# A change to a kernel

A Trainium2 kernel in Tile for eight cores. Each change is traced through the code before it is run; then its result is given, and at the end why.

## The inputs

From the reference program:

~~~python
kernel_name = 'mk_macaron_d1_jaxref_r4_f051a0'
~~~

The reference program's inputs, by name, type and shape, before any split over the cores:

~~~text
L0_attn_x: bfloat16 [1, 2048, 512]
L0_attn_wq: bfloat16 [512, 512]
L0_attn_wk: bfloat16 [512, 128]
L0_attn_wv: bfloat16 [512, 128]
L0_attn_wo: bfloat16 [512, 512]
L0_ffn_router_w: bfloat16 [8, 512]
L0_ffn_w1: bfloat16 [8, 512, 256]
L0_ffn_w2: bfloat16 [8, 512, 256]
L0_ffn_w3: bfloat16 [8, 256, 512]
~~~

## The kernel

This version passes the check below.

~~~python
import math
import ml_dtypes
import numpy as np
from concourse import bass, mybir
F = mybir.dt.float32
B = mybir.dt.bfloat16
AF = mybir.ActivationFunctionType
AL = mybir.AluOpType
ENG = mybir.EngineType
T, D, QH, KVH, HD, G = 2048, 512, 16, 4, 32, 4
NE, DFF = 8, 256
NC_ = 8
TOK = T // NC_
P = 128
GROUPS = [list(range(8))]
EPS = 1e-5
SAFE = 60.0
def input_shard_spec():
    return {}
def _tables():
    freqs = 1.0 / 10000.0 ** (np.arange(0, HD, 2, dtype=np.float32) / HD)
    t = np.arange(T, dtype=np.float32)
    ang = t[:, None] * freqs[None, :]
    cos = np.tile(np.cos(ang), (1, 2))
    sin = np.tile(np.sin(ang), (1, 2))
    cs = np.zeros((NC_, P, 2 * TOK + 17), np.float32)
    for c in range(NC_):
        tok = 8 * np.arange(TOK) + c
        cs[c, :, :TOK] = np.tile(cos[tok].T, (4, 1))
        cs[c, :, TOK:2 * TOK] = np.tile(sin[tok].T, (4, 1))
        p = np.arange(P)
        tk = 8 * (p % 16) + p // 16
        tq = 8 * np.arange(16) + c
        cs[c, :, 2 * TOK:-1] = (tk[:, None] <= tq[None, :])
        cs[c, :, -1] = c
    rot = np.zeros((P, 2 * P + 4), np.float32)
    rot[:, :P] = np.eye(P)
    for g in range(4):
        for d in range(16):
            rot[g * 32 + d + 16, P + g * 32 + d] = -1.0
            rot[g * 32 + d, P + g * 32 + d + 16] = 1.0
        rot[g * 32:g * 32 + 32, 2 * P + g] = 1.0
    bf = ml_dtypes.bfloat16
    return cs.astype(bf), rot.astype(bf)
def kernel(tc, ins, outs):
    nc = tc.nc
    out = outs[0]
    x = ins["L0_attn_x"]
    cs_np, rot_np = _tables()
    cs_d = nc.inline_tensor(cs_np, name="rope_mask_tables")
    rot_d = nc.inline_tensor(rot_np, name="rot_ident")
    pid = nc.sync.partition_id()
    from contextlib import ExitStack
    with ExitStack() as es:
        cst = es.enter_context(tc.sbuf_pool(name="cst", bufs=1))
        wk_ = es.enter_context(tc.sbuf_pool(name="wrk", bufs=2))
        gd = es.enter_context(tc.sbuf_pool(name="gd", bufs=1))
        ps = es.enter_context(tc.psum_pool(name="ps", bufs=1))
        xr = x[0].rearrange("(j r) d -> r j d", r=NC_)
        xin = [cst.tile([P, D], B, name=f"xin{t}") for t in range(2)]
        w1 = [cst.tile([P, 4, DFF], B, name=f"w1_{e}") for e in range(NE)]
        w2 = [cst.tile([P, 4, DFF], B, name=f"w2_{e}") for e in range(NE)]
        w3 = [cst.tile([P, 2, D], B, name=f"w3_{e}") for e in range(NE)]
        src = [(w1, "L0_ffn_w1"), (w2, "L0_ffn_w2"), (w3, "L0_ffn_w3")]
        def load_w(eng, i, e):
            tl, nm = src[i]
            eng.dma_start(out=tl[e][:], in_=ins[nm][e].rearrange("(k p) f -> p k f", p=P))
        ri = cst.tile([P, 2 * P + 4], B, name="ri")
        rw = cst.tile([NE, D], B, name="rw")
        load_w(nc.scalar, 0, 0)
        nc.scalar.dma_start(out=ri[:], in_=rot_d[:, :])
        nc.scalar.dma_start(out=rw[:], in_=ins["L0_ffn_router_w"][:, :])
        for t in range(2):
            nc.sync.dma_start(out=xin[t][:], in_=xr[bass.ds(pid, 1), t * P:(t + 1) * P, :].rearrange("o p d -> (o p) d"))
        load_w(nc.sync, 1, 0)
        for e in range(1, NE + 2):
            for i in range(2 if e < NE else 0):
                load_w(nc.sync, i, e)
            if e >= 2:
                load_w(nc.sync, 2, e - 2)
        wk = cst.tile([P, 4, P], B, name="wk")
        nc.sync.dma_start(out=wk[:], in_=ins["L0_attn_wk"].rearrange("(p k) f -> p k f", p=P))
        wv = cst.tile([P, 4, P], B, name="wv")
        nc.sync.dma_start(out=wv[:], in_=ins["L0_attn_wv"].rearrange("(p k) f -> p k f", p=P))
        cs = cst.tile([P, 2 * TOK + 17], B, name="cs")
        nc.sync.dma_start(out=cs[:], in_=cs_d[bass.ds(pid, 1), :, :].rearrange("o p d -> (o p) d"))
        wq = cst.tile([P, 4, D], B, name="wq")
        nc.sync.dma_start(out=wq[:], in_=ins["L0_attn_wq"].rearrange("(p k) f -> p k f", p=P))
        wo = cst.tile([P, 4, D], B, name="wo")
        nc.sync.dma_start(out=wo[:], in_=ins["L0_attn_wo"].rearrange("(k p) f -> p k f", p=P))
        es.enter_context(tc.manual_schedule(engines={ENG.PE, ENG.Activation, ENG.DVE, ENG.Pool}))
        ident = ri[:, 0:P]
        rotm = ri[:, P:2 * P]
        gsum = ri[:, 2 * P:]
        mtile = lambda name, shape=(P, 512), dt=F: ps.tile(list(shape), dt, name=name, tag="m", bufs=2)
        nhalf = cst.tile([P, 1], F, name="nhalf")
        nc.gpsimd.memset(nhalf[:], -0.5)
        t8 = []
        for t in range(2):
            q_ = cst.tile([P, 8], F, name=f"t8_{t}")
            nc.vector.memset(q_[:], 3.0e38)
            t8.append(q_)
        warm = cst.tile([P, D], B, name="warm")
        nc.vector.memset(warm[:], 0.0)
        def keep_warm(n):
            wps = mtile("wps")
            for i in range(n):
                nc.tensor.matmul(wps[:], warm[:, 0:P], warm, start=True, stop=True)
        keep_warm(11)
        KTa = cst.tile([P, 2, 8, NC_, 16], B, name="KT")
        KT = [KTa[:, t] for t in range(2)]
        VW = KVH * (HD + 1) + KVH
        VAa = cst.tile([P, 2, 8, VW], B, name="VA")
        VA = [VAa[:, t] for t in range(2)]
        ev = [cst.tile([P, 2, NC_, 256], B, name=f"ev{t}") for t in range(2)]
        cc = es.enter_context(tc.collective(
            replica_groups=GROUPS, shared_outs=[a[:] for a in [KTa, VAa] + ev], sems=6))
        scopy, vcopy, pcopy = nc.scalar.copy, nc.vector.tensor_copy, nc.gpsimd.tensor_copy
        class Norm:
            def __init__(self, src):
                self.src = src
                self.mv = wk_.tile([P, 2], F, name="mv", tag="mv")
                self.ve = wk_.tile([P, 1], F, name="ve", tag="ve")
            def bn(self):
                self.st = wk_.tile([P, 6], F, name="st", tag="st")
                nc.vector.bn_stats(self.st[:], self.src)
                return self
            def aggr(self):
                nc.vector.bn_aggr(self.mv[:], self.st[:])
                nc.vector.tensor_scalar_add(self.ve[:], self.mv[:, 1:2], EPS)
                return self
            def stats(self):
                return self.bn().aggr()
            def rstd(self):
                self.rs = wk_.tile([P, 1], F, name="rs", tag="rs")
                nc.gpsimd.tensor_tensor(self.rs[:], self.ve[:], nhalf[:], op=AL.pow)
                return self
            def scale(self):
                self.xn = wk_.tile([P, D], B, name="xn", tag="xn")
                nc.vector.tensor_scalar(self.xn[:], self.src, self.mv[:, 0:1], self.rs[:], op0=AL.subtract, op1=AL.mult)
                return self
        def transpose_to(dst, xn, eng, eng2=None, strided=False):
            tp = mtile("tp", (P, 4, P), B)
            for k in range(4):
                nc.tensor.transpose(tp[:, k, :], xn[:, k::4] if strided else xn[:, k * P:(k + 1) * P], ident)
            if eng2:
                eng(dst[:, 0:2], tp[:, 0:2])
                eng2(dst[:, 2:4], tp[:, 2:4])
            else:
                eng(dst, tp[:])
        def router_logits(t, xnT):
            lg = mtile("lg", (P, NE))
            for k in range(4):
                nc.tensor.matmul(lg[:], xnT[:, k, :], rwT[:, k, :], start=(k == 0), stop=(k == 3))
            l = wk_.tile([P, NE], F, name="l", tag="l")
            nc.vector.tensor_copy(l[:], lg[:])
            return l
        def router_weights(t, l):
            m8 = wk_.tile([P, 8], F, name="m8", tag="m8")
            nc.vector.max(m8[:], l[:])
            mid = wk_.tile([P, 1], F, name="mid", tag="mid")
            nc.vector.tensor_scalar(mid[:], m8[:, 0:1], m8[:, 1:2], -0.5, op0=AL.add, op1=AL.mult)
            th = wk_.tile([P, NE], F, name="th", tag="th")
            nc.scalar.activation(th[:], l[:], AF.Tanh, bias=mid[:], scale=1.0)
            nc.vector.tensor_copy(t8[t][:, 0:2], m8[:, 0:2])
            r = wk_.tile([P, NE], F, name="r", tag="r")
            nc.vector.match_replace(r[:], t8[t][:], l[:], -3.0e38)
            sel = wk_.tile([P, NE], F, name="sel", tag="sel")
            nc.vector.tensor_tensor(sel[:], r[:], l[:], op=AL.not_equal)
            c0 = wk_.tile([P, NE], F, name="c0", tag="c0")
            nc.vector.scalar_tensor_tensor(c0[:], th[:], 1.0, sel[:], op0=AL.add, op1=AL.mult)
            c = wk_.tile([P, NE], B, name="c", tag="c")
            nc.vector.tensor_scalar(c[:], c0[:], 0.25, None, op0=AL.mult)
            return c
        def router_bcast(c, cb, eng, eng2=None):
            for h in range(2):
                cp = mtile("cp", (P, 4, P))
                for e in range(4):
                    nc.tensor.matmul(cp[:, e, :], c[:, 4 * h + e:4 * h + e + 1].to_broadcast([P, P]), ident, start=True, stop=True)
                (eng2 if h and eng2 else eng)(cb[:, 4 * h:4 * h + 4, :], cp[:])
        done = {}
        begun = set()
        class Expert:
            def __init__(self, e, xnT, cb, tag):
                n = self.n = P
                self.e, self.xnT, self.cb = e, xnT, cb
                if len(tag) == 2:
                    self.gv = [ps.tile([P, 2, n], F, name="gv", tag=k, bufs=2)[:] for k in tag]
                else:
                    gv = ps.tile([P, 2, 2, n], F, name="gv", tag=tag, bufs=2)
                    self.gv = [gv[:, i] for i in range(2)]
            def mms(self, i, w):
                for f in range(2):
                    for k in range(4):
                        nc.tensor.matmul(self.gv[i][:, f, :], w[:, k, f * P:(f + 1) * P], self.xnT[:, k, :], start=(k == 0), stop=(k == 3))
            def mm(self, i):
                self.mms(i, (w1, w2)[i][self.e])
                return self
            def project(self):
                return self.mm(0).mm(1).silu()
            def silu(self):
                return self.tanh().gate()
            def tanh(self):
                self.th = wk_.tile([P, 2, self.n], F, name="fth", tag="fth", bufs=3)
                nc.scalar.activation(self.th[:], self.gv[0], AF.Tanh, scale=0.5)
                return self
            def gate(self):
                self.u = wk_.tile([P, 2, self.n], B, name="fu", tag="fu", bufs=4)
                nc.vector.scalar_tensor_tensor(self.u[:], self.th[:], 1.0, self.gv[0], op0=AL.add, op1=AL.mult)
                return self
            def combine(self):
                return self.route(nc.vector).times_v()
            def route(self, eng):
                n = self.n
                self.uc = wk_.tile([P, 2, n], B, name="fuc", tag="fuc", bufs=3)
                eng.tensor_mul(self.uc[:], self.u[:], self.cb.unsqueeze(1).to_broadcast([P, 2, n]))
                return self
            def times_v(self):
                n = self.n
                self.h = wk_.tile([P, 2, n], B, name="fh", tag="fh", bufs=12)
                nc.vector.scalar_tensor_tensor(self.h[:], self.uc[:], 0.5, self.gv[1], op0=AL.mult, op1=AL.mult)
                return self
            def all(self):
                return self.project().combine()
            def down(self, accs):
                e, i = self.e, done.setdefault(id(accs), [0, accs])
                n = D // len(accs)
                for q, a in enumerate(accs):
                    self.down_part(a, slice(q * n, q * n + n), i[0], id(accs) in begun)
                i[0] += 1
            def down_part(self, a, c, i, begun=False):
                for f in range(2):
                    nc.tensor.matmul(a, self.h[:, f, :], w3[self.e][:, f, c], start=(i == 0 and f == 0 and not begun), stop=(i == NE - 1 and f == 1))
        def ptile(name, tag, bufs=2):
            return ps.tile([P, D], F, name=name, tag=tag, bufs=bufs)
        xnTj = [cst.tile([P, 4, P], B, name=f"xnTj{t}") for t in range(2)]
        cbj = [cst.tile([P, NE, P], B, name=f"cbj{t}") for t in range(2)]
        def ffn1(e, t, tag="s"):
            return Expert(e, xnTj[t][:], cbj[t][:, e, :], tag)
        n0, n1 = [Norm(xin[t][:]) for t in range(2)]
        n0.stats().rstd()
        n1.bn()
        n0.scale()
        n1.aggr().rstd()
        rwT = cst.tile([P, 4, NE], B, name="rwT")
        rps = mtile("rps", (P, 4, NE), B)
        for k in range(4):
            nc.tensor.transpose(rps[:, k, :], rw[:, k * P:(k + 1) * P], ri[0:NE, 0:NE])
        nc.scalar.copy(rwT[:], rps[:])
        transpose_to(xnTj[0][:], n0.xn, vcopy)
        n1.scale()
        l0 = router_logits(0, xnTj[0][:])
        c0 = router_weights(0, l0)
        queue = [ffn1(0, 0).mm(0)]
        transpose_to(xnTj[1][:], n1.xn, scopy)
        queue[0].mm(1).silu()
        queue.append(ffn1(1, 0).project())
        router_bcast(c0, cbj[0][:], vcopy, scopy)
        queue.append(ffn1(2, 0, "o").mm(0).mm(1))
        pd = []
        for kb in range(8):
            t_ = cst.tile([P, 4, 4, P], B, name=f"pd{kb}")
            if kb:
                nc.gpsimd.memset(t_[:, :, :, 0:16 * kb], 0.0)
            pd.append(t_)
        vb = [cst.tile([P, VW], B, name=f"vb{t}") for t in range(2)]
        vbh = [vb[t][:, 0:KVH * (HD + 1)].rearrange("p (g d) -> p g d", g=4) for t in range(2)]
        for t in range(2):
            nc.gpsimd.memset(vb[t][:], 1.0)
        one4 = cst.tile([4, P], B, name="one4")
        nc.gpsimd.memset(one4[:], 1.0)
        qza = cst.tile([P, 2, 4, 4, P], B, name="qz")
        qz = [qza[:, t] for t in range(2)]
        for t in range(2):
            nc.gpsimd.memset(qz[t], 0.0)
        x1 = [cst.tile([P, D], F, name=f"x1_{t}") for t in range(2)]
        xnT2 = [cst.tile([P, 4, P], B, name=f"xnT2_{t}") for t in range(2)]
        for ex in queue[:2]:
            ex.combine()
        queue[2].silu().combine()
        queue.append(ffn1(3, 0, "m").all())
        c1 = router_weights(1, router_logits(1, xnTj[1][:]))
        b0 = ffn1(0, 1, "o").project()
        acc1 = [[ptile(f"acc1{t}", "o")[:]] for t in range(2)]
        begun.add(id(acc1[0]))
        queue.append(ffn1(4, 0).all())
        nc.tensor.matmul(acc1[0][0], ident, xin[0][:], start=True, stop=False)
        queue.pop(0).down(acc1[0])
        queue.append(ffn1(5, 0).all())
        queue.pop(0).down(acc1[0])
        router_bcast(c1, cbj[1][:], scopy)
        queue.pop(0).down(acc1[0])
        bq = [b0.combine()]
        queue.pop(0).down(acc1[0])
        for e in range(6, NE):
            queue.append(ffn1(e, 0).all())
            queue.pop(0).down(acc1[0])
        bq.append(ffn1(1, 1).all())
        def ffn1_b(e, tag="s"):
            bq.append(ffn1(e, 1, tag).all())
            bq.pop(0).down(acc1[1])
        while queue:
            queue.pop(0).down(acc1[0])
        nA = Norm(acc1[0][0]).stats().rstd().scale()
        wkr = cst.tile([P, 4, KVH, 2, HD // 2], B, name="wkr")
        wkv = wk[:].rearrange("p k (g i d) -> p k g i d", g=4, i=2)
        for k in range(4):
            nc.gpsimd.tensor_scalar_mul(wkr[:, k, :, 0, :], wkv[:, k, :, 1, :], -1.0)
            nc.gpsimd.tensor_copy(wkr[:, k, :, 1, :], wkv[:, k, :, 0, :])
        ffn1_b(2)
        ffn1_b(3, "m")
        wqp = cst.tile([P, 4, 4, KVH, HD], B, name="wqp")
        for k in range(4):
            (scopy if k < 2 else nc.gpsimd.tensor_copy)(wqp[:, k, :, :, :], wq[:, k, :].rearrange("p (g h d) -> p h g d", g=4, h=4))
        kT = [cst.tile([P, P], B, name=f"kT{t}") for t in range(2)]
        qT = [cst.tile([P, 4, P], B, name=f"qT{t}") for t in range(2)]
        def cos_sin(t):
            return cs[:, t * P:(t + 1) * P], cs[:, TOK + t * P:TOK + (t + 1) * P]
        def kv(t):
            X = xnT2[t]
            cosb, sinb = cos_sin(t)
            pk = ps.tile([P, 3, P], F, name="pk", tag="m", bufs=2)
            for i in range(3):
                for k in range(4):
                    if i == 2:
                        nc.tensor.matmul(pk[:, 2, :], X[:, k, :], wv[:, k, :], start=(k == 0), stop=(k == 3))
                    else:
                        w = wk[:, k, :] if i == 0 else wkr[:, k].rearrange("p g i d -> p (g i d)")
                        nc.tensor.matmul(pk[:, i, :], w, X[:, k, :], start=(k == 0), stop=(k == 3))
            ka = wk_.tile([P, P], F, name="ka", tag="ka")
            kb_ = wk_.tile([P, P], F, name="kb", tag="kb")
            nc.vector.tensor_mul(ka[:], pk[:, 0, :], cosb)
            nc.vector.tensor_mul(kb_[:], pk[:, 1, :], sinb)
            nc.scalar.copy(vbh[t][:, :, 0:HD], pk[:, 2, :].rearrange("p (g d) -> p g d", g=4))
            nc.vector.tensor_add(kT[t][:], ka[:], kb_[:])
            box["n"] = cc.remote_dma_broadcast_einops(KT[t], kT[t][:], remote_sem=cc.sems[t], repeat="R p (k j) -> S p k R j", sizes={"k": 8})
            nc.vector.tensor_mul(k2[t][:], kT[t][:], kT[t][:])
        k2 = [cst.tile([P, P], B, name=f"k2_{t}") for t in range(2)]
        box = {}
        def v_send(t, eng):
            nps = mtile("nps", (P, 4))
            nc.tensor.matmul(nps[:], k2[t][:], gsum, start=True, stop=True)
            eng(vb[t][:, KVH * (HD + 1):], nps[:])
            n = box["n"] + cc.remote_dma_broadcast_einops(VA[t], vb[t][:], remote_sem=cc.sems[t], repeat="R (k j) f -> S (R j) k f", sizes={"k": 8})
            cc.wait_inc(cc.sems[t], n, acquire=[KT[t], VA[t]])
        def q_proj_part(t, pq, hs):
            for h in hs:
                for k in range(4):
                    nc.tensor.matmul(pq[:, h, :], wqp[:, k, h].rearrange("p g d -> p (g d)"), xnT2[t][:, k, :], start=(k == 0), stop=(k == 3))
        def q_copy(pq, eng):
            qb = wk_.tile([P, 4, P], B, name="qb", tag="qb", bufs=1)
            eng(qb[:], pq[:])
            return qb
        def q_proj(t, eng):
            pq = ps.tile([P, 4, P], F, name="pq", tag="m", bufs=2)
            q_proj_part(t, pq, range(4))
            return q_copy(pq, eng)
        def q_cos(t, qb, eng):
            a = wk_.tile([P, 4, P], B, name="ra", tag="ra", bufs=1)
            eng.tensor_mul(a[:], qb[:], cos_sin(t)[0].unsqueeze(1).to_broadcast([P, 4, P]))
            return a
        def q_rope(t, qb, a):
            sinb = cos_sin(t)[1]
            pr = ps.tile([P, 4, P], F, name="pr", tag="m", bufs=2)
            nc.tensor.matmul(pr[:], rotm, qb[:], start=True, stop=True)
            b_ = wk_.tile([P, 4, P], B, name="rb", tag="rb", bufs=1)
            nc.vector.tensor_mul(b_[:], pr[:], sinb.unsqueeze(1).to_broadcast([P, 4, P]))
            nc.vector.tensor_add(qT[t][:], a[:], b_[:])
        def q_spread(t, engs):
            for g in range(4):
                rows = slice(32 * g, 32 * g + 32)
                engs[g](qz[t][rows, g], qT[t][rows])
        qm = cst.tile([4, 2], F, name="qm")
        dg4 = cst.tile([4, 2, 4], B, name="dg4")
        qg = cst.tile([P, 2, KVH], F, name="qg")
        sb = cst.tile([P, 24], F, name="sb")
        fx = cst.tile([P, 24], F, name="fx")
        mx = cst.tile([P, 2], B, name="mx")
        safe = cst.tile([1, 2], mybir.dt.int32, name="safe")
        q2 = xnTj
        def q_squares(t, qb, eng):
            eng.tensor_mul(q2[t][:], qb[:], qb[:])
        def q_max(t):
            nq = mtile("nq", (4, D))
            nc.tensor.matmul(nq[:], gsum, q2[t][:], start=True, stop=True)
            nc.vector.tensor_reduce(qm[:, t:t + 1], nq[:], axis=mybir.AxisListType.X, op=AL.max)
            nc.vector.tensor_scalar(dg4[:, t], ident[0:4, 0:4], qm[:, t:t + 1], None, op0=AL.mult)
        def q_bcast(t):
            qp = mtile("qp", (P, 4))
            nc.tensor.matmul(qp[:], one4[:], dg4[:, t], start=True, stop=True)
            nc.vector.tensor_copy(qg[:, t], qp[:])
        def key_bounds(c, k, t):
            pr = wk_.tile([P, 8, KVH], F, name="kpr", tag="kpr")
            nc.vector.tensor_mul(pr[:], VA[k][:, :, KVH * (HD + 1):], qg[:, t].unsqueeze(1).to_broadcast([P, 8, KVH]))
            nc.vector.tensor_reduce(sb[:, c], pr[:], axis=mybir.AxisListType.X, op=AL.max)
            nc.vector.tensor_scalar(fx[:, c], sb[:, c], SAFE * SAFE * HD, 1.0 / math.sqrt(HD), op0=AL.is_le, op1=AL.mult)
        def bound_max(t):
            nc.vector.tensor_reduce(mx[:, t:t + 1], sb[:, 8 * t:8 + 16 * t], axis=mybir.AxisListType.X, op=AL.max)
        def bound(t):
            mp = mtile("mp", (1, P), B)
            nc.tensor.transpose(mp[:], mx[:, t:t + 1], ident)
            m2 = wk_.tile([1, 1], F, name="m2", tag="m2")
            nc.vector.tensor_reduce(m2[:], mp[:], axis=mybir.AxisListType.X, op=AL.max)
            nc.vector.tensor_scalar(safe[:, t:t + 1], m2[:], SAFE * SAFE * HD, None, op0=AL.is_le)
        def guard(t):
            ok = nc.values_load(safe[0:1, t:t + 1], min_val=0, max_val=1)
            with tc.If(ok < 1):
                guarded(t)
        def guarded(t):
            f1 = lambda name, n=1: gd.tile([P, n], F, name=name)
            ws = wk_.tile([P, 1024], F, name="gw", tag="pt", bufs=4)
            io, ss, thr = ws[:, 0:512], ws[:, 512:1024], f1("thr", 4)
            m, m1, rd, oa = f1("gm"), f1("gm1"), f1("grd"), f1("goa", HD + 1)
            neg, pp, pT = [pd[i][:].rearrange("p g h n -> p (g h n)")[:, 0:512] for i in (1, 2, 3)]
            nc.gpsimd.iota(io, pattern=[[128, 4], [1, 8], [8, 16]], base=0, channel_multiplier=-8, allow_small_or_imprecise_dtypes=True)
            nc.gpsimd.iota(thr[:], pattern=[[-512, 4]], base=8 * P * t, channel_multiplier=0, allow_small_or_imprecise_dtypes=True)
            cf = f1("cf")
            nc.gpsimd.tensor_copy(cf[:], cs[:, 2 * TOK + 16:2 * TOK + 17])
            nc.vector.tensor_scalar(thr[:], thr[:], cf[:], None, op0=AL.add)
            ktf = KTa[:].rearrange("p t k r j -> p (t k r j)")
            vaf = VAa[:].rearrange("p t k f -> p (t k f)")
            qzf = qz[t].rearrange("p g h n -> p (g h n)")
            with tc.For_i(0, QH) as i:
                def scores(ch):
                    sp = mtile("gs")
                    nc.tensor.matmul(sp[:], qzf[:, bass.ds(i * P, P)], ktf[:, bass.ds(ch * 512, 512)], start=True, stop=True)
                    nc.vector.tensor_scalar(neg, io, thr[:, bass.ds(ch, 1)], -1e30, op0=AL.is_gt, op1=AL.mult)
                    nc.vector.scalar_tensor_tensor(ss, sp[:], 1.0 / math.sqrt(HD), neg, op0=AL.mult, op1=AL.add)
                nc.vector.memset(m[:], -3e38)
                nc.vector.memset(oa[:], 0.0)
                with tc.For_i(0, 2 + 2 * t) as ch:
                    scores(ch)
                    nc.vector.tensor_reduce(m1[:], ss, axis=mybir.AxisListType.X, op=AL.max)
                    nc.vector.tensor_tensor(m[:], m[:], m1[:], op=AL.max)
                nc.vector.tensor_scalar_mul(m[:], m[:], -1.0)
                with tc.For_i(0, 2 + 2 * t) as ch:
                    scores(ch)
                    nc.scalar.activation(pp, ss, AF.Exp, bias=m[:], scale=1.0)
                    tp = mtile("gt", (P, 4, P), B)
                    for k in range(4):
                        nc.tensor.transpose(tp[:, k, :], pp[:, k * P:k * P + P], ident)
                    nc.vector.tensor_copy(pT.rearrange("p (k n) -> p k n", k=4), tp[:])
                    op = mtile("go", (P, HD + 1))
                    for k in range(4):
                        nc.tensor.matmul(op[:], pT[:, k * P:k * P + P], vaf[:, bass.ds(ch * (4 * VW) + k * VW + (i // G) * (HD + 1), HD + 1)], start=(k == 0), stop=(k == 3))
                    nc.vector.tensor_add(oa[:], oa[:], op[:])
                nc.vector.reciprocal(rd[:], oa[:, HD:HD + 1])
                nc.vector.tensor_scalar(osb[t][:, bass.ds(i * HD, HD)], oa[:, 0:HD], rd[:], None, op0=AL.mult)
            if t == 0:
                for p_ in pd[1:4]:
                    nc.vector.memset(p_[:], 0.0)
        b4 = ffn1(4, 1).mm(0)
        transpose_to(xnT2[0][:], nA.xn, scopy, strided=True)
        b4.mm(1).tanh()
        bq.pop(0).down(acc1[1])
        kv(0)
        qb = q_proj(0, scopy)
        nc.scalar.copy(x1[0][:], acc1[0][0])
        v_send(0, vcopy)
        qa = q_cos(0, qb, nc.gpsimd)
        nc.scalar.activation(q2[0][:], qb[:], AF.Square)
        bq.append(b4.gate().combine())
        b5 = ffn1(5, 1).mm(0).mm(1).tanh()
        q_rope(0, qb, qa)
        q_max(0)
        q_spread(0, [vcopy, scopy, pcopy, pcopy])
        bq.pop(0).down(acc1[1])
        b6 = ffn1(6, 1, "o").mm(0).mm(1).tanh()
        q_bcast(0)
        key_bounds(slice(0, 8), 0, 0)
        bound_max(0)
        bq.pop(0).down(acc1[1])
        bq.append(b5.gate().combine())
        bq.append(b6.gate().combine())
        mask = cs[:, 2 * TOK:2 * TOK + 16]
        osb = [cst.tile([P, D], B, name=f"osb{t}") for t in range(2)]
        x2 = [cst.tile([P, D], F, name=f"x2_{t}") for t in range(2)]
        xnT3 = [cst.tile([P, 4, P], B, name=f"xnT3_{t}") for t in range(2)]
        cb2 = [cst.tile([P, NE, P], B, name=f"cb2_{t}") for t in range(2)]
        class Attention:
            def __init__(self, t, order, extra):
                self.t, self.extra = t, extra
                self.pieces = [(kb, gs) for kb in order for gs in ([range(4)] if kb - 8 * t >= 4 else [range(2), range(2, 4)])]
                self.first, self.last = order[0], order[-1]
                self.left = len(self.pieces)
                self.pts = {}
                self.o = None
            def scores(self, kb, gs):
                t = self.t
                diag = kb >= 8 * t
                if kb not in self.pts:
                    self.pts[kb] = pd[kb - 8 * t] if diag else wk_.tile([P, 4, 4, P], B, name="pt", tag="pt", bufs=4)
                pt = self.pts[kb]
                lo = max(0, 16 * (kb - 8 * t))
                n = P - lo
                kt = KT[kb // 8][:, kb % 8, :, :].rearrange("p r j -> p (r j)")
                sp = ps.tile([P, len(gs), 1024 // len(gs)], F, name="sc", tag="s", bufs=2)
                s = sp[:, :, 0:4 * n].rearrange("p g (h j) -> p g h j", h=4)
                for i, g in enumerate(gs):
                    if diag:
                        nc.tensor.matmul(s[:, i], kt, qz[t][:, g, :, lo:P], start=True, stop=True)
                    else:
                        rows = slice(32 * g, 32 * g + 32)
                        nc.tensor.matmul(s[:, i], kt[rows], qT[t][rows, :, lo:P], start=True, stop=True, tile_position=(32 * g, 0))
                g0, g1 = gs[0], gs[-1] + 1
                nc.scalar.activation(pt[:, g0:g1, :, lo:P], s, AF.Exp, scale=fx[:, 8 * t + kb:8 * t + kb + 1])
                if diag:
                    dg = pt[:, g0:g1, :, lo:lo + 16].rearrange("p g h j -> p (g h) j")
                    nc.gpsimd.tensor_mul(dg, dg, mask.unsqueeze(1).to_broadcast([P, 4 * len(gs), 16]))
            def pv(self, kb, gs):
                if self.o is None:
                    self.ob = [ps.tile([P, D], F, name=f"o{i}", tag="o", bufs=2) for i in range(2)]
                    self.o = [a[:, 0:8 * (HD + 1)].rearrange("p (h d) -> p h d", h=8) for a in self.ob]
                pt = self.pts[kb]
                for g in gs:
                    gp = g // 2
                    start = kb == self.first and g % 2 == 0
                    for h in range(4):
                        nc.tensor.matmul(self.o[gp][:, 4 * (g % 2) + h, :], pt[:, g, h, :], VA[kb // 8][:, kb % 8, g * (HD + 1):(g + 1) * (HD + 1)],
                                         start=(start and h == 0), stop=(kb == self.last), skip_group_check=True)
                self.left -= 1
                if self.left == 0:
                    for i in range(2):
                        rd = wk_.tile([P, 8, 1], F, name="rd", tag="rd")
                        nc.vector.reciprocal(rd[:], self.o[i][:, :, HD:HD + 1])
                        nc.vector.tensor_mul(osb[self.t][:, 256 * i:256 * i + 256].rearrange("p (h d) -> p h d", h=8), self.o[i][:, :, 0:HD], rd[:].to_broadcast([P, 8, HD]))
            def warm(self, gp, n):
                for _ in range(n):
                    nc.tensor.matmul(self.ob[gp][:, 8 * (HD + 1):D], warm[:, 0:P], warm[:, 8 * (HD + 1):D],
                                     start=False, stop=False, skip_group_check=True)
        def attention(parts):
            wait = []
            for at in parts:
                for n, (kb, gs) in enumerate(at.pieces):
                    at.scores(kb, gs)
                    wait.append((at, kb, gs))
                    last = None
                    while len(wait) > 3 or (at is not wait[0][0] and len(wait) > 1):
                        last = wait.pop(0)
                        last[0].pv(*last[1:])
                    k = at.extra(n)
                    if k and last and last[0].left:
                        last[0].warm(last[2][-1] // 2, k)
            for at, kb, gs in wait:
                at.pv(kb, gs)
        def out_proj(t, eng, eng2=None):
            oT = wk_.tile([P, 4, P], B, name="oT", tag="oT")
            transpose_to(oT[:], osb[t], eng, eng2)
            return oT
        def out_proj2(t, oT, ks):
            if 0 in ks:
                box["po"] = mtile("po")
            for k in ks:
                nc.tensor.matmul(box["po"][:], oT[:, k, :], wo[:, k, :], start=(k == 0), stop=(k == 3))
        def out_proj3(t):
            nc.vector.tensor_add(x2[t][:], box["po"][:], x1[t][:])
            return Norm(x2[t][:])
        def extra_a(n):
            if n == 0:
                box["b7"] = ffn1(7, 1, "m").mm(0).mm(1).tanh()
            elif n == 1:
                bq.append(box["b7"].gate().combine())
                bq.pop(0).down(acc1[1])
            elif n == 2:
                bq.pop(0).down(acc1[1])
                bq.pop(0).down(acc1[1])
                nc.vector.tensor_add(x1[1][:], acc1[1][0], xin[1][:])
                box["n"] = Norm(x1[1][:]).stats().rstd()
            elif n == 3:
                box["n"].scale()
            elif n == 5:
                bound(0)
            elif n == 6:
                transpose_to(xnT2[1][:], box["n"].xn, vcopy, strided=True)
            elif n == 7:
                kv(1)
                box["pq"] = ps.tile([P, 4, P], F, name="pq", tag="m", bufs=2)
                q_proj_part(1, box["pq"], (0, 1))
            elif n == 8:
                q_proj_part(1, box["pq"], (2, 3))
                box["qb"] = q_copy(box["pq"], scopy)
                nc.scalar.activation(q2[1][:], box["qb"][:], AF.Square)
                box["qa"] = q_cos(1, box["qb"], nc.vector)
            elif n == 9:
                v_send(1, vcopy)
                q_rope(1, box["qb"], box["qa"])
            elif n == 10:
                q_max(1)
            elif n == 11:
                q_bcast(1)
                key_bounds(slice(8, 16), 0, 1)
                q_spread(1, [vcopy] * 4)
            return 0
        x1h = [cst.tile([P, D], B, name=f"x1h{q}") for q in range(2)]
        ha = []
        def ffn2_a(e, tag="m"):
            return Expert(e, xnT3[0][:], cb2[0][:, e, :], tag)
        def extra_b(n):
            if n == 0:
                guard(0)
            elif n == 1:
                key_bounds(slice(16, 24), 1, 1)
                bound_max(1)
            elif n == 2:
                box["oT"] = out_proj(0, vcopy)
            elif n == 3:
                out_proj2(0, box["oT"], range(4))
                box["n"] = out_proj3(0).stats().rstd()
            elif n == 4:
                bound(1)
                box["n"].scale()
                return 1
            elif n == 7:
                transpose_to(xnT3[0][:], box["n"].xn, vcopy)
            elif n == 8:
                box["l"] = router_logits(0, xnT3[0][:])
                box["c"] = router_weights(0, box["l"])
            elif n == 11:
                router_bcast(box["c"], cb2[0][:], vcopy)
            if 12 <= n < 28:
                if n % 2 == 0:
                    ha.append(ffn2_a(n // 2 - 6).mm(0))
                else:
                    ha[-1].mm(1).silu().combine()
            if n == 16:
                nc.vector.tensor_copy(x1h[0][:], x1[1][:])
                nc.vector.tensor_sub(x1h[1][:], x1[1][:], x1h[0][:])
            return 0
        at_b = Attention(1, [0, 8, 15, 9, 14, 10, 13, 11, 12] + list(range(1, 8)), extra_b)
        attention([Attention(0, [7, 0, 1, 2, 3, 4, 5, 6], extra_a), at_b])
        yb = [cst.tile([P, D], B, name=f"yb{t}") for t in range(2)]
        ov = out[0].rearrange("(t p r) d -> t p r d", t=2, r=NC_)
        def finish(t, acc, h, sem):
            c = slice(256 * h, 256 * h + 256)
            nc.vector.tensor_add(yb[t][:, c], acc, x2[t][:, c])
            n = cc.remote_dma_broadcast_einops(ev[t][:, h], yb[t][:, c], remote_sem=cc.sems[sem], repeat="R p f -> S p R f")
            cc.wait_inc(cc.sems[sem], n, acquire=[ev[t][:, h]])
            nc.sync.dma_start(out=ov[t][:, :, c], in_=ev[t][:, h])
        accA = [ptile("accA", "s")[:]]
        po = ptile("po", "s")
        for q in range(2):
            nc.tensor.matmul(po[:], ident, x1h[q][:], start=(q == 0), stop=False)
        for e in range(2):
            ha[e].down(accA)
        guard(1)
        oT = wk_.tile([P, 4, P], B, name="oT", tag="oT")
        transpose_to(oT[:], osb[1], vcopy)
        ha[2].down(accA)
        for k in range(4):
            nc.tensor.matmul(po[:], oT[:, k, :], wo[:, k, :], start=False, stop=(k == 3))
        nB = Norm(po[:]).stats().rstd().scale()
        nc.scalar.copy(x2[1][:], po[:])
        for e in range(3, NE - 1):
            ha[e].down(accA)
        transpose_to(xnT3[1][:], nB.xn, vcopy)
        ha[NE - 1].down(accA)
        def ffn2_b(e):
            return Expert(e, xnT3[1][:], cb2[1][:, e, :], {2: "s", 3: "m", 6: "sm", 7: "mo"}.get(e, "o"))
        cB = router_weights(1, router_logits(1, xnT3[1][:]))
        hb = []
        for h in range(2):
            hb.append(ffn2_b(h).project())
            finish(0, accA[0][:, 256 * h:256 * h + 256], h, 2 + h)
        accB = ps.tile([P, 128], F, name="accB0", tag="s", bufs=2)
        router_bcast(cB, cb2[1][:], scopy)
        hb.append(ffn2_b(2).mm(0).mm(1).tanh())
        for h in range(2):
            hb[h].combine()
        hb[2].gate().combine()
        hb.append(ffn2_b(3).all())
        quarter = lambda q: slice(128 * q, 128 * q + 128)
        hb[0].down_part(accB[:], quarter(0), 0)
        for e in range(4, NE - 2):
            hb.append(ffn2_b(e).project().route(nc.gpsimd))
            if e > 4:
                hb[e - 1].times_v()
            hb[e - 3].down_part(accB[:], quarter(0), e - 3)
        hb.append(ffn2_b(NE - 2).mm(0).tanh())
        hb.append(ffn2_b(NE - 1).mm(0).tanh())
        hb[NE - 2].gate().route(nc.gpsimd).mm(1)
        hb[NE - 3].times_v()
        hb[NE - 5].down_part(accB[:], quarter(0), NE - 5)
        hb[NE - 1].gate().route(nc.vector).mm(1)
        hb[NE - 2].times_v()
        hb[NE - 1].times_v()
        hb[NE - 4].down_part(accB[:], quarter(0), NE - 4)
        acc1q = ps.tile([P, 128], F, name="accB1", tag="m", bufs=2)
        hb[NE - 3].down_part(accB[:], quarter(0), NE - 3)
        for e in range(NE - 3):
            hb[e].down_part(acc1q[:], quarter(1), e)
        for q in range(4):
            if q:
                accB = acc1q if q == 1 else ps.tile([P, 128], F, name=f"accB{q}", tag="smos"[q], bufs=2)
            for e in range((NE - 2, NE - 3, 0, 0)[q], NE):
                hb[e].down_part(accB[:], quarter(q), e)
            nc.vector.tensor_add(yb[1][:, quarter(q)], accB[:], x2[1][:, quarter(q)])
            n = cc.remote_dma_broadcast_einops(ev[1][:, q // 2, :, quarter(q % 2)], yb[1][:, quarter(q)], remote_sem=cc.sems[4 + q // 2], repeat="R p f -> S p R f")
        for h in range(2):
            cc.wait_inc(cc.sems[4 + h], 2 * n, acquire=[ev[1][:, h]])
            nc.sync.dma_start(out=ov[1][:, :, 256 * h:256 * h + 256], in_=ev[1][:, h])
~~~

## The check

Each version is built for the chip and then run in the instruction-level simulator with its race detector on. The run must end, and the outputs must be finite and agree with the reference within bounds. A version can fail by a data race, a semaphore race, a deadlock, NaN or inf, wrong values, a read of memory that it has not written, or a refusal by the build. The simulator fills memory that was never written with NaN and refuses most reads of bytes that still belong to an earlier tile. Tile gives a tile its slot at its first write; tiles of one tag take their slots in the order in which the code first writes them, while other ready work may be reordered; a deadlock over slots is found when the kernel is built.

## Change 1, to the kernel above

~~~diff
--- before.py
+++ after.py
@@ -407,6 +407,7 @@
             with tc.If(ok < 1):
                 guarded(t)
         def guarded(t):
+            gtile = lambda name, shape=(P, 512), dt=F: ps.tile(list(shape), dt, name=name, tag="ms"[t], bufs=2)
             f1 = lambda name, n=1: gd.tile([P, n], F, name=name)
             ws = wk_.tile([P, 1024], F, name="gw", tag="pt", bufs=4)
             io, ss, thr = ws[:, 0:512], ws[:, 512:1024], f1("thr", 4)
@@ -422,7 +423,7 @@
             qzf = qz[t].rearrange("p g h n -> p (g h n)")
             with tc.For_i(0, QH) as i:
                 def scores(ch):
-                    sp = mtile("gs")
+                    sp = gtile("gs")
                     nc.tensor.matmul(sp[:], qzf[:, bass.ds(i * P, P)], ktf[:, bass.ds(ch * 512, 512)], start=True, stop=True)
                     nc.vector.tensor_scalar(neg, io, thr[:, bass.ds(ch, 1)], -1e30, op0=AL.is_gt, op1=AL.mult)
                     nc.vector.scalar_tensor_tensor(ss, sp[:], 1.0 / math.sqrt(HD), neg, op0=AL.mult, op1=AL.add)
@@ -436,11 +437,11 @@
                 with tc.For_i(0, 2 + 2 * t) as ch:
                     scores(ch)
                     nc.scalar.activation(pp, ss, AF.Exp, bias=m[:], scale=1.0)
-                    tp = mtile("gt", (P, 4, P), B)
+                    tp = gtile("gt", (P, 4, P), B)
                     for k in range(4):
                         nc.tensor.transpose(tp[:, k, :], pp[:, k * P:k * P + P], ident)
                     nc.vector.tensor_copy(pT.rearrange("p (k n) -> p k n", k=4), tp[:])
-                    op = mtile("go", (P, HD + 1))
+                    op = gtile("go", (P, HD + 1))
                     for k in range(4):
                         nc.tensor.matmul(op[:], pT[:, k * P:k * P + P], vaf[:, bass.ds(ch * (4 * VW) + k * VW + (i // G) * (HD + 1), HD + 1)], start=(k == 0), stop=(k == 3))
                     nc.vector.tensor_add(oa[:], oa[:], op[:])
@@ -621,7 +622,9 @@
                 if n % 2 == 0:
                     ha.append(ffn2_a(n // 2 - 6).mm(0))
                 else:
-                    ha[-1].mm(1).silu().combine()
+                    ha[-1].mm(1).tanh()
+                    if n < 27:
+                        ha[-1].gate().combine()
             if n == 16:
                 nc.vector.tensor_copy(x1h[0][:], x1[1][:])
                 nc.vector.tensor_sub(x1h[1][:], x1[1][:], x1h[0][:])
@@ -636,15 +639,16 @@
             n = cc.remote_dma_broadcast_einops(ev[t][:, h], yb[t][:, c], remote_sem=cc.sems[sem], repeat="R p f -> S p R f")
             cc.wait_inc(cc.sems[sem], n, acquire=[ev[t][:, h]])
             nc.sync.dma_start(out=ov[t][:, :, c], in_=ev[t][:, h])
+        guard(1)
         accA = [ptile("accA", "s")[:]]
         po = ptile("po", "s")
         for q in range(2):
             nc.tensor.matmul(po[:], ident, x1h[q][:], start=(q == 0), stop=False)
         for e in range(2):
             ha[e].down(accA)
-        guard(1)
         oT = wk_.tile([P, 4, P], B, name="oT", tag="oT")
         transpose_to(oT[:], osb[1], vcopy)
+        ha[NE - 1].gate().combine()
         ha[2].down(accA)
         for k in range(4):
             nc.tensor.matmul(po[:], oT[:, k, :], wo[:, k, :], start=False, stop=(k == 3))
~~~

### Trace

1. Hunks in order.
- `guarded` gains `gtile`, a PSUM tile with `tag="ms"[t]`, bufs 2.
- `gs`, `gt` and `go` move from `mtile` to `gtile`. They stay on "m" for t=0 and go to "s" for t=1.
- In `extra_b`, the odd steps keep `mm(1).tanh()`. `gate().combine()` runs only for `n < 27`.
- `guard(1)` moves ahead of `accA` and `po`, both on tag "s".
- `ha[NE - 1].gate().combine()` is added after `transpose_to(oT[:], osb[1], vcopy)`.

2. Sizes in PSUM. The "sc" tile is `[P, len(gs), 1024 // len(gs)]` in F, 4 KiB or two banks, so "s" takes four banks. "m" and "o" hold tiles of at most 2 KiB, two banks each. The total is eight. `gs` is 512 F = 2 KiB, `gt` is 4·128 bf16 = 1 KiB, and `go` is 33 F = 132 B. All fit a 4 KiB slot without widening it, and each matmul output stays in one bank, which is the Trainium skill's PSUM rule. Space does not change.

3. Does the index `n < 27` single out the right expert? `at_b.pieces`: kb 12 to 15 give one piece each (4), and the other twelve kb give two each (24), so n runs 0..27. n=12 creates ha[0] and n=13 finishes it. n=18/19 handle ha[3], gated as before. n=26 creates ha[7], and n=27 issues `mm(1).tanh()` only. Exactly ha[7] is deferred, and `ha[NE - 1]` is that object. `self.th` exists before `gate` reads it.

4. What stays live through the gap? ha[7].gv (one "m" slot, read by `gate` as gv[0] and by `times_v` as gv[1]) and ha[7].th (tag "fth", bufs 3). No `fth` is created between n=27 and the added line; the next is in `hb.append(ffn2_b(h).project())`, later. Tags fu, fuc and fh see the same creation order, with ha[7] last of ha. The th slot is safe.

5. Can the held "m" slot starve someone? Say ha[6].gv is in slot 0 and ha[7].gv in slot 1. ha[6] is fully consumed at n=25. For t=1 the guard now asks for "s", so nothing in it needs "m". Next on "m" is `tp` for oT: slot 0, free. The added gate and times_v then release slot 1. The next "m" tile is `tp` for xnT3[1], taking slot 1, whose release is earlier on every engine in code order. On DVE the order is oT copy, gate, route, times_v, then the nB statistics. The gate waits for ACT's tanh, which waits for PE's mm(1), both issued before the guard. No cycle forms.

6. Is "s" free at the moved guard? Every `sc` tile is read by its Exp inside `scores`, and `attention` has returned. The n=27 expert is on "m". `accA` and `po` are now first written after the guard, so they do not hold "s" across it. Inside, the first loop uses gs only; the second uses gs, then gt, then go over two slots. gs is consumed by `scalar_tensor_tensor` before go needs a slot; gt is copied into pT before a third request. This works with both slots, which are available. After it, `po` is first written by the x1h matmuls, then `accA` by `ha[0].down`; each finds a slot.

7. Does the earlier guard read anything not ready? It loads `safe[0:1, 1:2]`, written by `bound(1)` at n=4. It may overwrite `osb[1]`, whose normal values come from the last `pv`, already emitted; oT's transposes come after. Scratch `pd[1..3]` and tag "pt" were last read by the drained `pv` calls. The jump over po's x1h matmuls and two `down` calls touches none of these buffers.

8. Does t=0 change? "ms"[0] is "m", the same tag, bufs and shapes as `mtile`. `guard(0)` at n=0 keeps its place.

9. Consumers of ha[7].h: `ha[NE - 1].down(accA)` follows the xnT3[1] transpose, well after the added `combine`. Accumulation in accA: i counts 0..7, start at ha[0], stop at ha[7]; unchanged. Bank conflicts: tanh and gate read ha[7]'s bank after mm(1), while oT's transposes write the other "m" bank.

10. Weighing. No fault was met. The riskiest new access is the late read of ha[7].gv across `guard(1)`; it is closed by `tag="ms"[t]`, which keeps the guard off "m", with the guard placed before `accA` and `po`. How slots carry through an If in the builder is not printed, though the tags are balanced on exit. The forecast is a pass.

Verdict before the run: it passes the check (chance of passing: 88 in 100).

### Result

The version passed the check.

## Why change 1 passed

A near version deadlocked:

~~~text
concourse.bass_interp.DeadlockException: Deadlock detected!
Tile gs_2023 (needed by I-1985, BassTileConditionalBlock from kernel.py::407) is waiting for a slot of tag 'm' of pool 'ps' (bufs=2); only 1 of that tag's slots is held (by gv_1900), but this control-flow block can't start until as many are free as its body uses.
If the tiles on a line above must be live at the same time, raise bufs= for their tag or give some of them another tag.
Core 0, ins I-2063, InstMatmult from kernel.py::145 deadlocked waiting for instruction I-2060, InstTensorScalarPtr from kernel.py::448 to complete in instruction I-2063
[cut]
~~~

From that version to this one:

~~~diff
--- before.py
+++ after.py
@@ -408,4 +408,5 @@
                 guarded(t)
         def guarded(t):
+            gtile = lambda name, shape=(P, 512), dt=F: ps.tile(list(shape), dt, name=name, tag="ms"[t], bufs=2)
             f1 = lambda name, n=1: gd.tile([P, n], F, name=name)
             ws = wk_.tile([P, 1024], F, name="gw", tag="pt", bufs=4)
@@ -423,5 +424,5 @@
             with tc.For_i(0, QH) as i:
                 def scores(ch):
-                    sp = mtile("gs")
+                    sp = gtile("gs")
                     nc.tensor.matmul(sp[:], qzf[:, bass.ds(i * P, P)], ktf[:, bass.ds(ch * 512, 512)], start=True, stop=True)
                     nc.vector.tensor_scalar(neg, io, thr[:, bass.ds(ch, 1)], -1e30, op0=AL.is_gt, op1=AL.mult)
@@ -437,9 +438,9 @@
                     scores(ch)
                     nc.scalar.activation(pp, ss, AF.Exp, bias=m[:], scale=1.0)
-                    tp = mtile("gt", (P, 4, P), B)
+                    tp = gtile("gt", (P, 4, P), B)
                     for k in range(4):
                         nc.tensor.transpose(tp[:, k, :], pp[:, k * P:k * P + P], ident)
                     nc.vector.tensor_copy(pT.rearrange("p (k n) -> p k n", k=4), tp[:])
-                    op = mtile("go", (P, HD + 1))
+                    op = gtile("go", (P, HD + 1))
                     for k in range(4):
                         nc.tensor.matmul(op[:], pT[:, k * P:k * P + P], vaf[:, bass.ds(ch * (4 * VW) + k * VW + (i // G) * (HD + 1), HD + 1)], start=(k == 0), stop=(k == 3))
@@ -639,4 +640,5 @@
             cc.wait_inc(cc.sems[sem], n, acquire=[ev[t][:, h]])
             nc.sync.dma_start(out=ov[t][:, :, c], in_=ev[t][:, h])
+        guard(1)
         accA = [ptile("accA", "s")[:]]
         po = ptile("po", "s")
@@ -645,5 +647,4 @@
         for e in range(2):
             ha[e].down(accA)
-        guard(1)
         oT = wk_.tile([P, 4, P], B, name="oT", tag="oT")
         transpose_to(oT[:], osb[1], vcopy)
~~~

The place most likely to break is the PSUM slot that `ha[NE - 1]` keeps across `guard(1)`. At n=27 the code runs only `mm(1).tanh()`, so its `gv`, tag "m", stays live until `ha[NE - 1].gate().combine()`, written after the guard.

The message gives the deciding rule: a control-flow block cannot start until as many slots of a tag are free as its body uses. The near version had the same deferral, but its guard tiles were all on "m". Its message names `gs_2023` waiting and `gv_1900` as sole holder, which is the deferred expert's, since no other `gv` on "m" has a read written after a guard that stands behind it: one slot of two is held, and the body needs both. The release stands behind the block.

Here `tag="ms"[t]` puts the t=1 body on "s". That alone would not be enough at the old position: `accA` and `po` would each hold an "s" slot until after the guard. Moving `guard(1)` above them leaves both "s" slots free once the last `sc` tiles are read. For t=0 the tag remains "m", at n=0, before any `ha` exists. The retag without the move is not run. In the starting kernel the inline `silu().combine()` freed "m" before the guard.

On a chip. No chip run of this version is shown, and a pass in the simulator leaves that open.

The trace in hindsight. The forecast was right. Steps 5 and 6 decided it: the held "m" slot no longer meets the t=1 guard, and "both slots" of "s" are available there. Recounted: 4 + 2·12 = 28 pieces, n 0..27, ha[7] at 26/27; banks 4 + 2 + 2 = 8. Step 5's "taking slot 1" is a guess; the slot freed by oT's copy would serve as well, and the argument does not need it. Step 10 left open how slots carry through an If; the near version's message settles that they must be free before the block starts, which step 6's finding satisfies.

To carry over. When a change keeps a tile live across a conditional block, count the free slots of each tag the block's body uses at the point where the block stands. Retagging the body helps only if the new tag has that many slots free there; here the body uses both, so no holder of "s" may be released after the block.
